# Second attention stage re-pipelined (three score bank pairs, transposes copied out by two engines), and the output sum kept in the saved-feature buffer

A Trainium2 kernel in raw Bass, reviewed for correctness before it was run.

## The reference

~~~python
import numpy as np
import jax
import jax.numpy as jnp
def _softmax(x, axis=-1):
    return jax.nn.softmax(x, axis=axis)
def _gelu(x):
    return jax.nn.gelu(x, approximate=True)
def _silu(x):
    return jax.nn.silu(x)
def _sigmoid(x):
    return jax.nn.sigmoid(x)
def _layernorm(x, axis=-1, eps=1e-05):
    m = jnp.mean(x, axis=axis, keepdims=True)
    v = jnp.var(x, axis=axis, keepdims=True)
    return (x - m) / jnp.sqrt(v + eps)
def _scatter_add(tgt, idx, src, axis=0):
    return tgt.at[idx].add(src)
def _segment_sum(src, seg, n):
    return jax.ops.segment_sum(src, seg, n)
kernel_name = 'mk_xattn_seq_d2_seqx_r4_9209bc'
def setup_inputs(seed: int=0):
    np.random.seed(seed)
    _w = jnp.asarray
    def _rec_inputs():
        import jax
        import jax.numpy as jnp
        _rk = jax.random.key(seed)
        x = 7.22e-05 + 1 * jax.random.normal(jax.random.fold_in(_rk, 1), (32, 256, 256), jnp.float32)
        _lenS = 256 - jax.random.randint(jax.random.fold_in(_rk, 7), (32,), 0, max(1, 256 // 4) + 1, jnp.int32)
        _lenS2 = 256 - jax.random.randint(jax.random.fold_in(_rk, 8), (32,), 0, max(1, 256 // 4) + 1, jnp.int32)
        _ctx_1024P = jax.random.normal(jax.random.fold_in(_rk, 11), (32, 16, 256), jnp.float32)
        _ctx_1024c = jax.random.dirichlet(jax.random.fold_in(_rk, 511), 0.3 * jnp.ones((16,), jnp.float32), (32, 256))
        _ctx_1024t = jnp.einsum('bsk,bkd->bsd', _ctx_1024c, _ctx_1024P)
        _ctx_1024t = _ctx_1024t * jax.lax.rsqrt(jnp.mean(jnp.square(_ctx_1024t)) + 1e-12) * 0.953939
        ctx_1024 = 4.13588e-05 + 0.999923 * (_ctx_1024t + 0.3 * jax.random.normal(jax.random.fold_in(_rk, 611), (32, 256, 256), jnp.float32))
        return (x, ctx_1024)
    x, ctx_1024 = _rec_inputs()
    def _L0_xattn_setup():
        import jax, jax.numpy as jnp
        import numpy as np
        NH = 16
        key = jax.random.key(seed)
        ks = jax.random.split(key, 5)
        B, N, D = (4, 512, 256)
        return {'tgt': jax.random.normal(ks[0], (B, N, D), dtype=jnp.float32), 'memory': jax.random.normal(ks[1], (B, N, D), dtype=jnp.float32), 'Wq': jax.random.normal(ks[2], (D, D), dtype=jnp.float32) * (1.0 / np.sqrt(D)), 'Wk': jax.random.normal(ks[3], (D, D), dtype=jnp.float32) * (1.0 / np.sqrt(D)), 'Wv': jax.random.normal(ks[4], (D, D), dtype=jnp.float32) * (1.0 / np.sqrt(D))}
    _L0_xattn_all = _L0_xattn_setup()
    _L0_xattn_in = {k: v for k, v in _L0_xattn_all.items() if k in ('Wq', 'Wk', 'Wv')}
    del _L0_xattn_all
    def _L1_xattn_setup():
        import jax, jax.numpy as jnp
        import numpy as np
        EMBED_DIM = 256
        LN_EPS = 1e-05
        def _layernorm(x, w, b):
            m = jnp.mean(x, axis=-1, keepdims=True)
            v = jnp.mean(jnp.square(x - m), axis=-1, keepdims=True)
            return (x - m) * jax.lax.rsqrt(v + LN_EPS) * w + b
        def _attention(q, k, v, scale):
            scores = jnp.einsum('bqd,bkd->bqk', q, k) * scale
            probs = jax.nn.softmax(scores, axis=-1)
            return jnp.einsum('bqk,bkd->bqd', probs, v)
        key = jax.random.key(seed)
        ks = jax.random.split(key, 16)
        B, SQ, SK, D, H = (8, 577, 13271, EMBED_DIM, 4)
        return {'input_features': jax.random.normal(ks[0], (B, SK, D), jnp.float32), 'query_feature': jax.random.normal(ks[1], (B, SQ, D), jnp.float32), 'norm1_w': jax.random.uniform(ks[2], (D,), jnp.float32, 0.5, 1.5), 'norm1_b': jax.random.normal(ks[3], (D,), jnp.float32) * 0.1, 'norm2_w': jax.random.uniform(ks[4], (D,), jnp.float32, 0.5, 1.5), 'norm2_b': jax.random.normal(ks[5], (D,), jnp.float32) * 0.1, 'norm3_w': jax.random.uniform(ks[6], (D,), jnp.float32, 0.5, 1.5), 'norm3_b': jax.random.normal(ks[7], (D,), jnp.float32) * 0.1, 'gamma1': jax.random.uniform(ks[8], (D,), jnp.float32, 0.5, 1.5), 'gamma2': jax.random.uniform(ks[9], (D,), jnp.float32, 0.5, 1.5), 'fc1_w': jax.random.normal(ks[10], (H, D), jnp.float32) * (1.0 / np.sqrt(D)), 'fc1_b': jax.random.normal(ks[11], (H,), jnp.float32) * 0.01, 'fc2_w': jax.random.normal(ks[12], (D, H), jnp.float32) * (1.0 / np.sqrt(H)), 'fc2_b': jax.random.normal(ks[13], (D,), jnp.float32) * 0.01}
    _L1_xattn_all = _L1_xattn_setup()
    _L1_xattn_in = {k: v for k, v in _L1_xattn_all.items() if k in ('norm1_w', 'norm1_b', 'norm2_w', 'norm2_b', 'norm3_w', 'norm3_b', 'gamma1', 'gamma2', 'fc1_w', 'fc1_b', 'fc2_w', 'fc2_b')}
    del _L1_xattn_all
    return {'x': x, 'ctx_1024': ctx_1024, 'L0_xattn_Wq': _L0_xattn_in['Wq'], 'L0_xattn_Wk': _L0_xattn_in['Wk'], 'L0_xattn_Wv': _L0_xattn_in['Wv'], 'L1_xattn_norm1_w': _L1_xattn_in['norm1_w'], 'L1_xattn_norm1_b': _L1_xattn_in['norm1_b'], 'L1_xattn_norm2_w': _L1_xattn_in['norm2_w'], 'L1_xattn_norm2_b': _L1_xattn_in['norm2_b'], 'L1_xattn_norm3_w': _L1_xattn_in['norm3_w'], 'L1_xattn_norm3_b': _L1_xattn_in['norm3_b'], 'L1_xattn_gamma1': _L1_xattn_in['gamma1'], 'L1_xattn_gamma2': _L1_xattn_in['gamma2'], 'L1_xattn_fc1_w': _L1_xattn_in['fc1_w'], 'L1_xattn_fc1_b': _L1_xattn_in['fc1_b'], 'L1_xattn_fc2_w': _L1_xattn_in['fc2_w'], 'L1_xattn_fc2_b': _L1_xattn_in['fc2_b']}
def reference(x, ctx_1024, L0_xattn_Wq, L0_xattn_Wk, L0_xattn_Wv, L1_xattn_norm1_w, L1_xattn_norm1_b, L1_xattn_norm2_w, L1_xattn_norm2_b, L1_xattn_norm3_w, L1_xattn_norm3_b, L1_xattn_gamma1, L1_xattn_gamma2, L1_xattn_fc1_w, L1_xattn_fc1_b, L1_xattn_fc2_w, L1_xattn_fc2_b):
    import jax
    import jax.numpy as jnp
    def _L0_xattn_ref(tgt, memory, Wq, Wk, Wv):
        import jax, jax.numpy as jnp
        import numpy as np
        NH = 16
        B, N, D = tgt.shape
        dk = D // NH
        scale = 1.0 / np.sqrt(dk)
        q = (tgt @ Wq.T).reshape(B, N, NH, dk).transpose(0, 2, 1, 3)
        k = (memory @ Wk.T).reshape(B, N, NH, dk).transpose(0, 2, 1, 3)
        v = (memory @ Wv.T).reshape(B, N, NH, dk).transpose(0, 2, 1, 3)
        scores = jnp.einsum('bhqd,bhkd->bhqk', q, k) * scale
        probs = jax.nn.softmax(scores, axis=-1)
        att = jnp.einsum('bhqk,bhkd->bhqd', probs, v)
        att = att.transpose(0, 2, 1, 3).reshape(B, N, D)
        tgt2 = att[0]
        return tgt + tgt2
    def _L1_xattn_ref(input_features, query_feature, norm1_w, norm1_b, norm2_w, norm2_b, norm3_w, norm3_b, gamma1, gamma2, fc1_w, fc1_b, fc2_w, fc2_b):
        import jax, jax.numpy as jnp
        import numpy as np
        EMBED_DIM = 256
        LN_EPS = 1e-05
        def _layernorm(x, w, b):
            m = jnp.mean(x, axis=-1, keepdims=True)
            v = jnp.mean(jnp.square(x - m), axis=-1, keepdims=True)
            return (x - m) * jax.lax.rsqrt(v + LN_EPS) * w + b
        def _attention(q, k, v, scale):
            scores = jnp.einsum('bqd,bkd->bqk', q, k) * scale
            probs = jax.nn.softmax(scores, axis=-1)
            return jnp.einsum('bqk,bkd->bqd', probs, v)
        scale = EMBED_DIM ** (-0.5)
        norm_X = _layernorm(input_features, norm1_w, norm1_b)
        norm_F_L = _layernorm(query_feature, norm2_w, norm2_b)
        attended = _attention(norm_F_L, norm_X, norm_X, scale)
        h = jax.nn.gelu(attended @ fc1_w.T + fc1_b, approximate=False)
        cross_attended = h @ fc2_w.T + fc2_b
        norm_cross = _layernorm(cross_attended, norm3_w, norm3_b)
        self_attended = _attention(norm_cross, norm_cross, norm_cross, scale)
        skip_connect = cross_attended + gamma1 * self_attended
        return norm_F_L + gamma2 * skip_connect
    x = _L0_xattn_ref(x, ctx_1024, L0_xattn_Wq, L0_xattn_Wk, L0_xattn_Wv)
    x = _L1_xattn_ref(ctx_1024, x, L1_xattn_norm1_w, L1_xattn_norm1_b, L1_xattn_norm2_w, L1_xattn_norm2_b, L1_xattn_norm3_w, L1_xattn_norm3_b, L1_xattn_gamma1, L1_xattn_gamma2, L1_xattn_fc1_w, L1_xattn_fc1_b, L1_xattn_fc2_w, L1_xattn_fc2_b)
    return x
_drawn_inputs = setup_inputs
def setup_inputs(seed=0):
    import zlib
    import numpy as np
    out = dict(_drawn_inputs(seed))
    spreads = {}
    factors = {'L1_xattn_fc1_b': 4.736}
    for name, (base, spread) in spreads.items():
        noise = np.random.default_rng([zlib.crc32(name.encode()), seed]).standard_normal(out[name].shape)
        drawn = base * np.exp(spread * noise) if base else spread * noise
        out[name] = jnp.asarray(drawn.astype(out[name].dtype))
    for name, factor in factors.items():
        out[name] = (out[name] * factor).astype(out[name].dtype)
    return out
~~~

## The kernel before

This version passed the check below.

Parts that the change does not touch are left out, as marked.

~~~python
from contextlib import ExitStack
import concourse.bass as bass
from concourse import mybir
F32 = mybir.dt.float32
BF16 = mybir.dt.bfloat16
I32 = mybir.dt.int32
ALU = mybir.AluOpType
ACT = mybir.ActivationFunctionType
AX = mybir.AxisListType
P = 128
B = 32
N = 256
D = 256
NT = N // P
DC = D // P
TILES = B * NT
NH = 16
DK = D // NH
H = 4
U = H + 2
EPS = 1e-5
VW = 32
SCALE1 = float(D) ** -0.5
RSQRT_SEED = float(0x5F3759DF)
NEWTON = 3
NCHAIN = 9 + 3 * NEWTON
SLOTS_L = ((0, 1, 3), (3, 1, 2), (5, 1, 1))
SLOTS_R = ((0, 3, 2), (1, 3, 2), (2, 1, 1))
QUADS = B // 4
SLOT = 64
SU = 6 * U
CO = 2 * H + 2
SC = 6 * CO
HP = [(8 * o + 2 * i + e, 8 * o + 2 * i + e + 2) for o in range(2) for e in range(2) for i in (0, 2)]
NHP = len(HP)
COLS = {}
# ... lines 37 to 41 left out
NPAR = _n
def build(nc, x, ctx, x0t, c0t, wqt, wkt, wvt, params, out):
    stack = ExitStack()
    def sb(name, shape, dt=F32):
        return stack.enter_context(nc.sbuf_tensor(name, shape, dt))
    def sem(name):
        return stack.enter_context(nc.semaphore(name))
    psum = stack.enter_context(nc.psum_tensor("psum", [P, 8 * 512], F32))
    bank = [psum[:, 512 * i:512 * (i + 1)] for i in range(8)]
    def tiles(ap, w=256):
        return ap[:, 0:2 * w].rearrange("p (a b) -> p a b", a=2)
    par = sb("par", [P, NPAR])
    ident = sb("ident", [P, P])
    identb = sb("identb", [P, P], BF16)
    sel = sb("sel", [2 * VW, NT * P], BF16)
    meanw = sb("meanw", [P, P])
    scalew = sb("scalew", [P, P])
# ... lines 59 to 61 left out
    kTm = sb("kTm", [P, 2, 2, N])
    v1 = sb("v1", [P, NT, NH, VW])
    hmax = sb("hmax", [P, 4, NT])
    hsum = sb("hsum", [P, NT, NH])
# ... lines 66 to 74 left out
    XT, FT = sb("XT", [P, 2, DC, N]), sb("FT", [P, 2, DC, N])
    Fall = sb("Fall", [P, B * DC * N])
    nmax = sb("nmax", [P, 2, NT])
    E = sb("E", [P, 2, NT * N])
    PT = sb("PT", [P, 2, NT * N])
    V1 = sb("V1", [P, 4, NT, H + 1])
    OA = sb("OA", [P, QUADS, NT, 4, H + 1])
    a5c = sb("a5c", [P, DC, H + 1])
    MT = sb("MT", [P, DC, U])
    prodQ = sb("prodQ", [P, DC, (H + 1) ** 2])
    prodK = sb("prodK", [P, DC, U * U])
    Q = sb("Q", [P, (H + 1) ** 2])
    K = sb("K", [P, U * U])
# ... lines 88 to 100 left out
    cutR = wkT[:, :, :].rearrange("p c d -> p (c d)")[:, 0:TILES * U].rearrange("p (t k) -> p t k", k=U)
    sU = sb("sU", [P, 2, TILES, SLOT], BF16)
    sC = sb("sC", [P, TILES, SLOT], BF16)
    co = sb("co", [P, TILES, CO])
    Rt = sb("Rt", [P, DC, CO])
    Rcut = sb("Rcut", [P, DC, CO])
    stR = sb("stR", [P, DC, 2, SLOT], BF16)
    RT = sb("RT", [P, DC * P], BF16)
    sT = sb("sT", [P, 2, 2 * NT * P], BF16)
    nm2 = sb("nm2", [P, 2, 2, VW], BF16)
    nm2T = sb("nm2T", [2 * VW, 2, P], BF16)
    PT2 = sb("PT2", [P, 4, 2, NT * N])
    big = PT2[:, :, :, :].rearrange("p a m n -> p (a m n)")
    o2T = wqT
    OB = sb("OB", [P, TILES, U])
    rB = sb("rB", [P, TILES])
    cT = sb("cT", [P, 2, NT * P], BF16)
    fin = sb("fin", [P, 4, DC * N])
    oT = fin[:, 0:2, :]
    def c_(name, i=None, w=None):
        a, b = COLS[name]
        return par[:, a:b] if i is None else par[:, a + i:a + i + 1]
    par_in, q_in, k_in, v_in = sem("par_in"), sem("q_in"), sem("k_in"), sem("v_in")
    consts = sem("consts")
    q_mm, k_mm, v_mm = sem("q_mm"), sem("k_mm"), sem("v_mm")
    qT_ok, kT_ok, v1_ok = sem("qT_ok"), sem("kT_ok"), sem("v1_ok")
    s0_mm, max0_ok, exp0_ok = sem("s0_mm"), sem("max0_ok"), sem("exp0_ok")
    p0_mm, o0_mm = sem("p0_mm"), sem("o0_mm")
    oT_ok = [sem("oT_first"), sem("oT_second")]
    ot_mm = sem("ot_mm")
    pt0_ok = [sem("pt0_even"), sem("pt0_odd")]
    hsum_ok, tgt2_ok = sem("hsum_ok"), sem("tgt2_ok")
    c_in = [sem(f"c_in{j}") for j in range(4)]
    x_in = [sem(f"x_in{j}") for j in range(4)]
    y_ok, bn_ok = sem("y_ok"), sem("bn_ok")
    stat_ok, z_ok = sem("stat_ok"), sem("z_ok")
    xt_mm, yt_mm, XT_ok, FT_ok = sem("xt_mm"), sem("yt_mm"), sem("XT_ok"), sem("FT_ok")
    f_saved = [sem(f"f_saved{j}") for j in range(2)]
    s_mm, v_mm1, max_ok, exp_ok = sem("s_mm"), sem("v_mm1"), sem("max_ok"), sem("exp_ok")
    V1_ok, p_mm, PT_ok, o_mm, o_saved = sem("V1_ok"), sem("p_mm"), sem("PT_ok"), sem("o_mm"), sem("o_saved")
    alg = sem("alg")
    mean_mm, qk_mm, gelu_ok = sem("mean_mm"), sem("qk_mm"), sem("gelu_ok")
    r_mm, rt_ok, zero_ok = sem("r_mm"), sem("rt_ok"), sem("zero_ok")
    st_mm, sT_ok, right_ok = sem("st_mm"), sem("sT_ok"), sem("right_ok")
    s2_mm, max2_ok, m_mm, m_ok, s2m_mm = sem("s2_mm"), sem("max2_ok"), sem("m_mm"), sem("m_ok"), sem("s2m_mm")
    exp2_ok, o2_mm, o2_saved = sem("exp2_ok"), sem("o2_mm"), sem("o2_saved")
    o2T_ok, back_mm = sem("o2T_ok"), sem("back_mm")
    ct_mm, cT_ok, f_mm, fin_ok = sem("ct_mm"), sem("cT_ok"), sem("f_mm"), sem("fin_ok")
    out_done = [sem(f"out_done{j}") for j in range(4)]
    x_d = x.rearrange("b (p t) d -> b p (t d)", t=NT)
    c_d = ctx.rearrange("b (p t) d -> b p (t d)", t=NT)
    out_d = out.rearrange("b p c n -> b p (c n)")
    def phase(eng, step, first, last, g0, g1):
        for i in range(first, 4 * g0):
            step(i, i % 4, i // 4)
        with eng.Fori(g0, g1) as g:
            for j in range(4):
                step(g * 4 + j, j, g)
        for i in range(4 * g1, last):
            step(i, i % 4, i // 4)
    PAIRS = B // 2
    def live(i, k):
        return not isinstance(i, int) or 0 <= i + k < B
    def later(i, k):
        return not isinstance(i, int) or i + k >= 0
    ALG = {}
    def slots(to, w, place):
        a, step, n = place
        return to[:, :, 0:6 * w].rearrange("p t (s k) -> p t s k", k=w)[:, :, a:a + step * (n - 1) + 1:step, :]
    def repeated(v, n):
        return v.unsqueeze(2).to_broadcast([P, v.shape[1], n, v.shape[2]])
    def EH(n):
        return E[:, n, :] if n < 2 else PT2[:, 0, n - 2, :]
    SBANK = ((bank[3], bank[4]), (bank[2], bank[7]))
    def couple(v, q, t, half):
        first = 8 * q + 4 * t + 2 * half
        return v[:, first:first + 2, :].rearrange("p m r -> p (m r)")
    block = stack.enter_context(nc.Block())
    @block.sync
    def _(sp):
        sp.dma_start(par[:, :], params).then_inc(par_in, 16)
        for dst, src, arrived in ((x0T, x0t, q_in), (wqT, wqt, q_in), (c0T, c0t, k_in), (wkT, wkt, k_in),
                                  (wvT, wvt, v_in)):
            sp.dma_start(dst[:, :, :], src).then_inc(arrived, 16)
        def step(i, j, g):
            if live(i, 6):
                slot = (j + 6) % 4
                if later(i, 2):
                    sp.wait_ge(z_ok, 4 * (i + 3))
                sp.dma_start(cN[:, slot, :], c_d[i + 6, :, :]).then_inc(c_in[slot], 16)
                sp.dma_start(xN[:, slot, :], x_d[i + 6, :, :]).then_inc(x_in[slot], 16)
            if live(i, 1):
                sp.wait_ge(FT_ok, 2 * (i + 2))
                sp.dma_start(Fall[:, bass.ds((i + 1) * (DC * N), DC * N)],
                             FT[:, (j + 1) % 2, :, :].rearrange("p c n -> p (c n)"))\
                    .then_inc(f_saved[(j + 1) % 2], 16)
        phase(sp, step, -6, B, 1, 6)
        for s in f_saved:
            sp.wait_ge(s, 16 * (B // 2))
        for b in range(B):
            sp.wait_ge(fin_ok, b + 1)
            sp.dma_start(out_d[b, :, :], fin[:, b % 4, :]).then_inc(out_done[b % 4], 16)
        for s in out_done:
            sp.wait_ge(s, 16 * (B // 4))
    @block.vector
    def _(dve):
        count = [0]
        def link(ins, name=None):
            ins.then_inc(alg, 1)
            count[0] += 1
            dve.wait_ge(alg, count[0])
            if name:
                ALG[name] = count[0]
        def left_cuts(v, left, to, w):
            link(dve.tensor_copy(slots(to, w, SLOTS_L[0]), repeated(v, 3)))
            link(dve.tensor_tensor(left, v, to[:, :, 0:w], ALU.subtract))
            link(dve.tensor_copy(slots(to, w, SLOTS_L[1]), repeated(left, 2)))
            link(dve.tensor_tensor(to[:, :, 5 * w:6 * w], left, to[:, :, 3 * w:4 * w], ALU.subtract))
        def right_cuts(v, left, to, w):
            link(dve.tensor_copy(slots(to, w, SLOTS_R[0]), repeated(v, 2)))
            link(dve.tensor_copy(to[:, :, 5 * w:6 * w], v))
# ... lines 222 to 242 left out
        for e, m in enumerate(("even", "odd")):
            dve.tensor_scalar(kTm[:, e, :, :], tiles(bank[1]), c_(m), None, ALU.mult).then_inc(kT_ok, 1)
        dve.wait_ge(qk_mm, 1)
        link(dve.tensor_copy(Q[:, :], bank[7][:, 0:(H + 1) ** 2]))
        link(dve.tensor_copy(K[:, :], bank[7][:, 64:64 + U * U]), "QK")
        for p in range(NHP + 1):
            if p < NHP:
# ... lines 250 to 252 left out
                for m in range(2):
                    dve.tensor_reduce(hmax[:, 2 * (p % 2) + m, :], tiles(SBANK[p % 2][m]), AX.X, ALU.max, negate=True)\
                        .then_inc(max0_ok, 1)
            if p >= 1:
# ... lines 257 to 260 left out
        dve.wait_ge(o0_mm, NHP)
        dve.tensor_copy(oT[:, 1, :], bank[1][:, :]).then_inc(oT_ok[1], 1)
        dve.wait_ge(ot_mm, 1)
        for t in range(NT):
# ... lines 265 to 271 left out
        def rsqrt(v, y, t, chain):
            chain(dve.tensor_scalar(y.bitcast(I32), v.bitcast(I32), 1, None, ALU.logical_shift_right))
            chain(dve.tensor_scalar(y.bitcast(I32), y.bitcast(I32), -1.0, RSQRT_SEED, ALU.mult, ALU.add))
            for _ in range(NEWTON):
                chain(dve.tensor_tensor(t, y, y, ALU.mult))
                chain(dve.scalar_tensor_tensor(t, t, -0.5, v, ALU.mult, ALU.mult))
                chain(dve.scalar_tensor_tensor(y, t, 1.5, y, ALU.add, ALU.mult))
        def output_operand(part):
            if part == 0:
                link(dve.tensor_tensor(g12[:, :], c_("g1"), c_("g2"), ALU.mult))
                for c in range(DC):
                    link(dve.tensor_scalar(Rt[:, c, 0:H], a5[:, c, 0:H], c_("g2", c), None, ALU.mult))
                    link(dve.tensor_scalar(Rt[:, c, H:CO], MT[:, c, :], g12[:, c:c + 1], None, ALU.mult))
                    link(dve.scalar_tensor_tensor(Rt[:, c, CO - 1:CO], a5[:, c, H:H + 1], c_("g2", c),
                                                  Rt[:, c, CO - 1:CO], ALU.mult, ALU.add))
                dve.wait_ge(zero_ok, 4)
            else:
                left_cuts(Rt[:, :, :], Rcut[:, :, :], stR[:, :, part - 1, :], CO)
                ALG["stR"] = count[0]
        def step(i, j, g):
            if isinstance(i, int) and 1 <= i <= 3:
                output_operand(i - 1)
            if live(i, 4):
# ... lines 295 to 300 left out
                if m == 1:
# ... lines 302 to 313 left out
                    inc(dve.tensor_tensor(apart, half[:, :, 1:2], half[:, :, 4:5], ALU.subtract))
                    inc(dve.tensor_tensor(total, half[:, :, 1:2], half[:, :, 4:5], ALU.add))
                    chain(dve.tensor_tensor(squares, half[:, :, 2:3], half[:, :, 5:6], ALU.add))
                    inc(dve.tensor_scalar(nmean[:, pr, :], mv[:, 0, :], -0.5, None, ALU.mult))
                    chain(dve.tensor_tensor(apart, apart, apart, ALU.mult))
                    chain(dve.scalar_tensor_tensor(vps[:, pr, :], mv[:, 1, :], D / 4.0, mv[:, 2, :], ALU.mult, ALU.add))
                    chain(dve.tensor_scalar(vps[:, pr, :], vps[:, pr, :], 1.0 / D, EPS, ALU.mult, ALU.add))
                    rsqrt(vps[:, pr, :], rstd[:, pr, :], nwt[:, pr, :], chain)
            if live(i, 0):
                dve.wait_ge(s_mm, i + 1)
                if later(i, -2):
                    dve.wait_ge(exp_ok, 2 * i - 2)
                dve.tensor_reduce(nmax[:, j % 2, :], tiles(bank[2 + j % 2]), AX.X, ALU.max, negate=True)\
                    .then_inc(max_ok, 1)
                dve.wait_ge(v_mm1, i + 1)
# ... lines 329 to 339 left out
        def spread(ap, w):
            return ap.unsqueeze(2).to_broadcast([P, TILES, w])
        def quadratic(dst, v, m, n):
            w = big[:, 0:TILES * n * n].rearrange("p (t j i) -> p t j i", t=TILES, j=n)
            link(dve.tensor_tensor(w, v.unsqueeze(2).to_broadcast([P, TILES, n, n]),
                                   m.rearrange("p (j i) -> p j i", j=n).unsqueeze(1).to_broadcast([P, TILES, n, n]),
                                   ALU.mult))
            link(dve.tensor_reduce(dst, w, AX.X, ALU.add))
        dve.wait_ge(o_saved, B)
        oa = OA[:, :, :, :, :].rearrange("p q t i k -> p (q t i) k")
        ut = u[:, :, :]
        link(dve.reciprocal(rA[:, :].unsqueeze(2), oa[:, :, H:H + 1]))
        link(dve.tensor_tensor(hpre[:, :, :], oa[:, :, 0:H], spread(rA[:, :], H), ALU.mult))
        link(dve.tensor_tensor(hpre[:, :, :], hpre[:, :, :], c_("fc1b").unsqueeze(1).to_broadcast([P, TILES, H]),
                               ALU.add), "hpre")
        dve.wait_ge(gelu_ok, 1)
        quadratic(W5[:, :, :], ha[:, :, :], Q[:, :], H + 1)
        link(dve.tensor_tensor(W5[:, :, :], W5[:, :, :], ha[:, :, :], ALU.mult))
        link(dve.tensor_reduce(var[:, :], W5[:, :, :], AX.X, ALU.add))
        link(dve.tensor_scalar(var[:, :], var[:, :], EPS, None, ALU.add))
        rsqrt(var[:, :], r3[:, :], t3[:, :], link)
        link(dve.tensor_tensor(ut[:, :, 0:H + 1], ha[:, :, :], spread(r3[:, :], H + 1), ALU.mult), "u")
        quadratic(uK[:, :, :], ut, K[:, :], U)
        dve.wait_ge(zero_ok, 8)
        left_cuts(uK[:, :, :], cut[:, :, 0:U], sU[:, 0, :, :], U)
        ALG["left"] = count[0]
        def maxima(p):
            r = p % 2
            dve.wait_ge(s2_mm, p + 1)
            if p >= 2:
                dve.wait_ge(m_mm, p - 1)
            dve.tensor_reduce(nm2[:, r, :, 0:NT], psum[:, 1024 * r:1024 * (r + 1)].rearrange("p (m t k) -> p m t k", m=2, t=NT),
                              AX.X, ALU.max, negate=True).then_inc(max2_ok, 1)
        def collected(q):
            dve.wait_ge(o2_mm, q + 1)
            if q >= 2:
                dve.wait_ge(back_mm, q - 1)
            dve.tensor_copy(o2T[:, q % 2, :], bank[6][:, 0:N]).then_inc(o2T_ok, 1)
        def returned(q):
            dve.wait_ge(back_mm, q + 1)
            dve.tensor_copy(OB[:, 8 * q:8 * (q + 1), :],
                            bank[7][:, 0:NT * P].rearrange("p (t k) -> p t k", k=VW)[:, :, 0:U]).then_inc(o2_saved, 1)
        for p in range(PAIRS):
            maxima(p)
            if p % 2 == 1 and p >= 3:
                collected((p - 3) // 2)
            if p % 2 == 0 and p >= 4:
                returned((p - 4) // 2)
        collected(QUADS - 1)
        returned(QUADS - 2)
        returned(QUADS - 1)
        dve.wait_ge(o2_saved, QUADS)
        ob = OB[:, :, :]
        link(dve.reciprocal(rB[:, :].unsqueeze(2), ob[:, :, U - 1:U]))
        link(dve.tensor_tensor(co[:, :, H:CO - 1], ob[:, :, 0:H + 1], spread(rB[:, :], H + 1), ALU.mult))
        link(dve.tensor_copy(co[:, :, 0:H], ha[:, :, 0:H]))
        right_cuts(co[:, :, :], cut[:, :, :], sC[:, :, :], CO)
        ALG["sC"] = count[0]
        for b in range(B):
            dve.wait_ge(f_mm, b + 1)
            if b >= 4:
                dve.wait_ge(out_done[b % 4], 16 * (b // 4))
            dve.tensor_tensor(fin[:, b % 4, :], bank[b % 4], Fall[:, b * (DC * N):(b + 1) * (DC * N)], ALU.add)\
                .then_inc(fin_ok, 1)
    @block.gpsimd
    def _(pool):
        pool.memset(ident[:, :], 0.0).then_inc(consts, 1)
        pool.memset(identb[:, :], 0.0).then_inc(consts, 1)
        pool.memset(sel[:, :], 0.0).then_inc(consts, 1)
        pool.wait_ge(consts, 3)
        pool.affine_select(out=ident[:, :], in_=ident[:, :], compare_op=ALU.not_equal, fill=1.0, base=0,
                           pattern=[[-1, P]], channel_multiplier=1).then_inc(consts, 1)
        pool.affine_select(out=identb[:, :], in_=identb[:, :], compare_op=ALU.not_equal, fill=1.0, base=0,
                           pattern=[[-1, P]], channel_multiplier=1).then_inc(consts, 1)
        for m in range(2):
            if m == 1:
                pool.wait_ge(consts, 6)
            pool.affine_select(out=sel[:, :], in_=sel[:, :], compare_op=ALU.not_equal, fill=1.0, base=-VW * m,
                               pattern=[[-1, NT], [0, P]], channel_multiplier=1).then_inc(consts, 1)
        pool.memset(meanw[:, :], 1.0 / D).then_inc(consts, 1)
        pool.memset(scalew[:, :], SCALE1).then_inc(consts, 1)
        pool.memset(v1[:, :, :, DK:DK + 1], 1.0).then_inc(consts, 1)
        pool.memset(V1[:, :, :, H:H + 1], 1.0).then_inc(consts, 1)
        pool.memset(v1[:, :, :, DK + 1:VW], 0.0).then_inc(consts, 1)
        pool.memset(ha[:, :, H:H + 1], 1.0).then_inc(zero_ok, 1)
        pool.memset(u[:, :, U - 1:U], 1.0).then_inc(zero_ok, 1)
        pool.memset(co[:, :, CO - 1:CO], 1.0).then_inc(zero_ok, 1)
        pool.memset(stR[:, :, :, :], 0.0).then_inc(zero_ok, 1)
        pool.memset(nm2[:, :, :, :], 0.0).then_inc(zero_ok, 1)
        for side in range(2):
            pool.memset(sU[:, side, :, SU:SLOT], 0.0).then_inc(zero_ok, 1)
        pool.memset(sC[:, :, SC:SLOT], 0.0).then_inc(zero_ok, 1)
        def step(i, j, g):
# ... lines 433 to 437 left out
            if live(i, 5):
                slot = (j + 5) % 4
                use = g * 4 + j + 5 - slot
                if isinstance(i, int) and i + 5 == 0:
                    pool.wait_ge(tgt2_ok, NT)
                pool.wait_ge(x_in[slot], use * 4 + 16)
                pool.tensor_tensor(xN[:, slot, :], xN[:, slot, :], tgt2[:, :, :].rearrange("p t d -> p (t d)"),
                                   ALU.add).then_inc(y_ok, 1)
            if live(i, 3):
                for t in range(2 * NT):
# ... lines 448 to 450 left out
                    pool.tensor_scalar(dst[:, zslot, cols], src[:, zslot, cols], nmean[:, pair, k:k + 1],
                                       rstd[:, pair, k:k + 1], ALU.add, ALU.mult).then_inc(z_ok, 1)
        phase(pool, step, -5, B, 1, 6)
        pool.wait_ge(alg, ALG["u"])
        pool.wait_ge(zero_ok, 8)
        to = sU[:, 1, :, :]
        def rlink(ins):
            ins.then_inc(right_ok, 1)
        rlink(pool.tensor_copy(slots(to, U, SLOTS_R[0]), repeated(u[:, :, :], 2)))
        rlink(pool.tensor_copy(to[:, :, 5 * U:6 * U], u[:, :, :]))
        pool.wait_ge(right_ok, 2)
        rlink(pool.tensor_tensor(cutR[:, :, :], u[:, :, :], to[:, :, 0:U], ALU.subtract))
        pool.wait_ge(right_ok, 3)
        rlink(pool.tensor_copy(slots(to, U, SLOTS_R[1]), repeated(cutR[:, :, :], 2)))
        pool.wait_ge(right_ok, 4)
        rlink(pool.tensor_tensor(to[:, :, 2 * U:3 * U], cutR[:, :, :], to[:, :, U:2 * U], ALU.subtract))
    @block.scalar
    def _(act):
        act.wait_ge(q_mm, 1)
        act.activation(qT[:, :, :], tiles(bank[0]), ACT.Copy, scale=float(DK) ** -0.5).then_inc(qT_ok, 1)
        act.wait_ge(v_mm, 1)
        act.wait_ge(consts, 10)
        for t in range(NT):
            act.activation(v1[:, t, :, 0:DK], bank[2][:, t * D:(t + 1) * D].rearrange("p (h k) -> p h k", h=NH),
                           ACT.Copy).then_inc(v1_ok, 1)
        for p in range(NHP + 1):
            if p == 6:
                act.wait_ge(o0_mm, NHP // 2)
                act.activation(oT[:, 0, :], bank[0][:, :], ACT.Copy).then_inc(oT_ok[0], 1)
            if p < NHP:
                for m in range(2):
# ... lines 482 to 485 left out
                    for t in range(NT):
                        act.activation(EH(n)[:, t * N:(t + 1) * N], SBANK[p % 2][m][:, t * N:(t + 1) * N], ACT.Exp,
                                       bias=hmax[:, n, t:t + 1]).then_inc(exp0_ok, 1)
            if p >= 1:
                act.wait_ge(p0_mm, 2 * p - 1)
                if p >= 2:
                    act.wait_ge(o0_mm, p - 1)
                act.activation(PT[:, 0, :], bank[5][:, :], ACT.Copy).then_inc(pt0_ok[0], 1)
        def step(i, j, g):
            n = (j + 1) % 2
            if live(i, 1):
                act.wait_ge(yt_mm, i + 2)
                if later(i, -1):
                    act.wait_ge(s_mm, i)
                    act.wait_ge(f_saved[n], (g * 4 + j + 1 - n) * 8)
                for c in range(DC):
                    act.activation(FT[:, n, c, :], bank[1][:, c * N:(c + 1) * N], ACT.Identity,
# ... lines 503 to 508 left out
            if live(i, 0):
# ... lines 510 to 512 left out
                for t in range(NT):
                    act.activation(E[:, j % 2, t * N:(t + 1) * N], bank[2 + j % 2][:, t * N:(t + 1) * N], ACT.Exp,
                                   bias=nmax[:, j % 2, t:t + 1]).then_inc(exp_ok, 1)
            if live(i, -1):
                act.wait_ge(p_mm, i)
                if later(i, -3):
                    act.wait_ge(o_mm, i - 2)
                act.activation(PT[:, n, :], bank[4 + n][:, :], ACT.Copy).then_inc(PT_ok, 1)
        phase(act, step, -1, B + 1, 1, 7)
        act.wait_ge(r_mm, 1)
        act.activation(RT[:, :], bank[5][:, 0:DC * P // 2].bitcast(BF16), ACT.Copy).then_inc(rt_ok, 1)
        act.wait_ge(alg, ALG["hpre"])
        act.activation(ha[:, :, 0:H], hpre[:, :, :], ACT.Gelu).then_inc(gelu_ok, 1)
        def turned(p):
            act.wait_ge(st_mm, p + 1)
            if p >= 2:
                act.wait_ge(s2_mm, p - 1)
            act.activation(sT[:, p % 2, :], bank[4][:, 0:NT * P].bitcast(BF16), ACT.Copy).then_inc(sT_ok, 1)
        def maxima_turned(p):
            act.wait_ge(m_mm, p + 1)
            if p >= 2:
                act.wait_ge(s2m_mm, p - 1)
            act.activation(nm2T[:, p % 2, :], bank[5][0:2 * VW, 0:P // 2].bitcast(BF16), ACT.Copy).then_inc(m_ok, 1)
        def weights(p):
            act.wait_ge(s2m_mm, p + 1)
            if p >= 4:
                act.wait_ge(o2_mm, p // 2 - 1)
            act.activation(PT2[:, p % 4, :, :].rearrange("p m n -> p (m n)"),
                           psum[:, 1024 * (p % 2):1024 * (p % 2 + 1)], ACT.Exp).then_inc(exp2_ok, 1)
        turned(0)
        turned(1)
        for p in range(PAIRS):
            maxima_turned(p)
            if p + 2 < PAIRS:
                turned(p + 2)
            weights(p)
        for p in range(PAIRS):
            act.wait_ge(ct_mm, p + 1)
            if p >= 2:
                act.wait_ge(f_mm, 2 * p - 2)
            act.activation(cT[:, p % 2, :], bank[4 + p % 2][:, 0:NT * P // 2].bitcast(BF16), ACT.Copy).then_inc(cT_ok, 1)
    @block.tensor
    def _(pe):
        pe.wait_ge(par_in, 16)
        pe.wait_ge(consts, 9)
        a5 = c_("a5").rearrange("p (c k) -> p c k", c=DC)
        for c in range(DC):
            last = pe.matmul(bank[6][:, 0:H + 1], meanw[:, :], a5[:, c, :], start=c == 0, stop=c == DC - 1)
        last.then_inc(mean_mm, 1)
        for arrived, n, w, src, b, done in ((q_in, 32, wqT, x0T, 0, q_mm), (k_in, 32, wkT, c0T, 1, k_mm)):
            pe.wait_ge(arrived, n)
            for o in range(2):
                for c in range(DC):
                    last = pe.matmul(bank[b][:, o * N:(o + 1) * N], w[:, c, o * P:(o + 1) * P], src[:, c, :],
# ... lines 567 to 583 left out
        for p in range(NHP + 2):
            if p < NHP:
                if p >= 2:
                    pe.wait_ge(exp0_ok, 4 * (p - 1))
                for t in range(NT):
                    for m, h in enumerate(HP[p]):
                        o, q, e = h // 8, 32 * ((h % 8) // 2), h % 2
                        last = pe.matmul(SBANK[p % 2][m][:, t * N:(t + 1) * N], qT[q:q + 32, o, t * P:(t + 1) * P],
                                         kTm[q:q + 32, e, o, :], start=True, stop=True)
                last.then_inc(s0_mm, 1)
            if 1 <= p <= NHP:
# ... lines 595 to 597 left out
                for m in range(2):
                    pe.wait_ge(exp0_ok, 4 * (p - 1) + 2 * (m + 1))
                    n = 2 * ((p - 1) % 2) + m
                    for k in range(NT):
                        for t in range(NT):
                            last = pe.transpose(bank[5 + m][:, k * N + t * P:k * N + (t + 1) * P],
                                                EH(n)[:, t * N + k * P:t * N + (k + 1) * P], ident[:, :])
                    last.then_inc(p0_mm, 1)
            if p >= 2:
# ... lines 607 to 610 left out
                for k in range(NT):
                    for m, h in enumerate(HP[p - 2]):
                        four, row = h // 4, VW * (h % 4)
                        last = pe.matmul(bank[four // 2][row:row + VW, (four % 2) * N:(four % 2 + 1) * N],
                                         v1[:, k, h, :], PT[:, m, k * N:(k + 1) * N],
                                         start=k == 0, stop=k == NT - 1, skip_group_check=True)
                last.then_inc(o0_mm, 1)
        for group in range(NH // 4):
            pe.wait_ge(oT_ok[group // 2], 1)
            for t in range(NT):
                last = pe.transpose(bank[5 + t][:, group * P:(group + 1) * P],
                                    oT[:, group // 2, (group % 2) * N + t * P:(group % 2) * N + (t + 1) * P], ident[:, :])
        last.then_inc(ot_mm, 1)
        fc1 = fc1s
        def step(i, j, g):
            n = (j + 1) % 2
            if live(i, 1):
# ... lines 628 to 631 left out
                for b, z, done in ((0, zc, xt_mm), (1, zy, yt_mm)):
                    for c in range(DC):
                        for t in range(NT):
                            last = pe.transpose(bank[b][:, c * N + t * P:c * N + (t + 1) * P],
                                                z[:, (j + 1) % 4, t * D + c * P:t * D + (c + 1) * P], ident[:, :])
                    last.then_inc(done, 1)
            if live(i, 0):
# ... lines 639 to 654 left out
            if live(i, -1):
# ... lines 656 to 658 left out
                for k in range(NT):
                    for t in range(NT):
                        last = pe.transpose(bank[4 + n][:, k * N + t * P:k * N + (t + 1) * P],
                                            E[:, n, t * N + k * P:t * N + (k + 1) * P], ident[:, :])
                last.then_inc(p_mm, 1)
            if live(i, -2):
# ... lines 665 to 669 left out
                    pe.wait_ge(alg, ALG["QK"])
                for t in range(NT):
                    for k in range(NT):
                        last = pe.matmul(bank[7][:, t * (H + 1):(t + 1) * (H + 1)],
                                         PT[:, j % 2, k * N + t * P:k * N + (t + 1) * P], V1[:, (j + 2) % 4, k, :],
                                         start=k == 0, stop=k == NT - 1)
                last.then_inc(o_mm, 1)
        phase(pe, step, -1, B + 2, 1, 7)
        pe.wait_ge(PT_ok, B)
        pe.wait_ge(alg, ALG["stR"])
        for c in range(DC):
            last = pe.transpose(bank[5][:, c * P // 2:(c + 1) * P // 2].bitcast(BF16),
                                stR[:, c, :, :].rearrange("p m r -> p (m r)"), identb[:, :])
        last.then_inc(r_mm, 1)
        pe.wait_ge(rt_ok, 1)
        def turn(p):
            if p >= 1:
                pe.wait_ge(sT_ok, p)
            for side in range(2):
                for t in range(NT):
                    k = (side * NT + t) * P // 2
                    last = pe.transpose(bank[4][:, k:k + P // 2].bitcast(BF16), couple(sU[:, side, :, :], p // 2, t, p % 2),
                                        identb[:, :])
            last.then_inc(st_mm, 1)
        def scores(p):
            pe.wait_ge(sT_ok, p + 1)
            if p >= 2:
                pe.wait_ge(exp2_ok, p - 1)
            for k in range(NT):
                for m in range(2):
                    rows = slice(SLOT * m, SLOT * m + SU)
                    last = pe.matmul(bank[2 * (p % 2) + m][:, k * N:(k + 1) * N],
                                     sT[rows, p % 2, k * P:(k + 1) * P], sT[rows, p % 2, NT * P:2 * NT * P],
                                     start=k == 0, stop=True, skip_group_check=True)
            last.then_inc(s2_mm, 1)
        def maxima_turn(p):
            pe.wait_ge(max2_ok, p + 1)
            if p >= 1:
                pe.wait_ge(m_ok, p)
            pe.transpose(bank[5][0:2 * VW, 0:P // 2].bitcast(BF16), nm2[:, p % 2, :, :].rearrange("p m r -> p (m r)"),
                         identb[:, :]).then_inc(m_mm, 1)
        def shift(p):
            pe.wait_ge(m_ok, p + 1)
            for t in range(NT):
                for m in range(2):
                    rows = slice(VW * m, VW * m + NT)
                    last = pe.matmul(tiles(bank[2 * (p % 2) + m])[:, :, t * P:(t + 1) * P],
                                     sel[rows, t * P:(t + 1) * P],
                                     nm2T[rows, p % 2, :].unsqueeze(1).to_broadcast([NT, NT, P]), start=False, stop=True,
                                     skip_group_check=True)
            last.then_inc(s2m_mm, 1)
        def attend(q):
            pe.wait_ge(exp2_ok, 2 * q + 2)
            if q >= 1:
                pe.wait_ge(o2T_ok, q)
            for k in range(NT):
                for i in range(4):
                    last = pe.matmul(bank[6][VW * i:VW * i + U, 0:N], u[:, 8 * q + 4 * k + i, :],
                                     PT2[:, (2 * q + i // 2) % 4, i % 2, k * N:(k + 1) * N], start=k == 0, stop=k == NT - 1,
                                     skip_group_check=True)
            last.then_inc(o2_mm, 1)
        def back(q):
            pe.wait_ge(o2T_ok, q + 1)
            if q >= 1:
                pe.wait_ge(o2_saved, q)
            for t in range(NT):
                last = pe.transpose(bank[7][:, t * P:(t + 1) * P], o2T[:, q % 2, t * P:(t + 1) * P], ident[:, :])
            last.then_inc(back_mm, 1)
        pe.wait_ge(alg, ALG["left"])
        pe.wait_ge(right_ok, 5)
        pe.wait_ge(zero_ok, 8)
        turn(0)
        scores(0)
        turn(1)
        scores(1)
        for p in range(PAIRS):
            maxima_turn(p)
            if p % 2 == 0 and p >= 2:
                attend(p // 2 - 1)
            if p + 2 < PAIRS:
                turn(p + 2)
            shift(p)
            if p % 2 == 1 and p >= 3:
                back((p - 3) // 2)
            if p + 2 < PAIRS:
                scores(p + 2)
        attend(QUADS - 1)
        back(QUADS - 1)
        def turn3(p):
            if p >= 2:
                pe.wait_ge(cT_ok, p - 1)
            for t in range(NT):
                last = pe.transpose(bank[4 + p % 2][:, t * P // 2:(t + 1) * P // 2].bitcast(BF16),
                                    couple(sC, p // 2, t, p % 2), identb[:, :])
            last.then_inc(ct_mm, 1)
        pe.wait_ge(alg, ALG["sC"])
        turn3(0)
        for p in range(PAIRS):
            if p + 1 < PAIRS:
                turn3(p + 1)
            pe.wait_ge(cT_ok, p + 1)
            for m in range(2):
                rows = slice(SLOT * m, SLOT * m + SC)
                if p >= 2:
                    pe.wait_ge(fin_ok, p * 2 + m - 3)
                for c in range(DC):
                    last = pe.matmul(bank[2 * (p % 2) + m][:, c * N:(c + 1) * N], RT[rows, c * P:(c + 1) * P],
                                     cT[rows, p % 2, :], start=True, stop=True)
                last.then_inc(f_mm, 1)
    stack.close()
def kernel(**inputs):
# ... lines 781 to 784 left out
    def columns(v):
        return v.reshape(DC, P, -1).transpose(1, 0, 2).reshape(P, -1)
    def by_feature(m):
        return m.T.reshape(DC, P, -1).transpose(1, 0, 2)
    def tokens(m):
        return m.reshape(P, NT, D).transpose(1, 0, 2).reshape(N, D)
    even = (np.arange(P) // DK % 2 == 0).astype(np.float32)
    pieces = {
# ... lines 793 to 809 left out
    args = [nc.dram_tensor(k, v.shape, mybir.dt.from_np(v.dtype), kind="ExternalInput").ap() for k, v in arrays.items()]
    args.append(nc.dram_tensor("out", (B, P, DC, N), F32, kind="ExternalOutput").ap())
    build(nc, *args)
    got = run_bass_kernel_spmd(nc, [arrays], core_ids=[0]).results[0]["out"]
    return got.reshape(B, P, DC, NT, P).transpose(0, 4, 3, 2, 1).reshape(B, N, D)
~~~

## The change

The second attention stage gets three PSUM bank pairs for scores instead of two, so the tensor engine can run further ahead of the row maxima and the exponentials. The operand transposes and the maxima transposes share bank 6, and the attended sums and their transposes back share bank 7. Copying turned operands out of PSUM is split between ScalarE (even pairs) and VectorE (odd pairs), each with its own semaphore. The last addition is done in place in `Fall`, which removes the four-slot `fin` ring and its waits on output DMAs.

~~~diff
--- before.py
+++ after.py
@@ -114,10 +114,9 @@
     o2T = wqT
     OB = sb("OB", [P, TILES, U])
     rB = sb("rB", [P, TILES])
     cT = sb("cT", [P, 2, NT * P], BF16)
-    fin = sb("fin", [P, 4, DC * N])
-    oT = fin[:, 0:2, :]
+    oT = sb("oT", [P, 2, DC * N])
     def c_(name, i=None, w=None):
         a, b = COLS[name]
         return par[:, a:b] if i is None else par[:, a + i:a + i + 1]
     par_in, q_in, k_in, v_in = sem("par_in"), sem("q_in"), sem("k_in"), sem("v_in")
@@ -140,14 +139,15 @@
     V1_ok, p_mm, PT_ok, o_mm, o_saved = sem("V1_ok"), sem("p_mm"), sem("PT_ok"), sem("o_mm"), sem("o_saved")
     alg = sem("alg")
     mean_mm, qk_mm, gelu_ok = sem("mean_mm"), sem("qk_mm"), sem("gelu_ok")
     r_mm, rt_ok, zero_ok = sem("r_mm"), sem("rt_ok"), sem("zero_ok")
-    st_mm, sT_ok, right_ok = sem("st_mm"), sem("sT_ok"), sem("right_ok")
+    st_mm, right_ok = sem("st_mm"), sem("right_ok")
+    sT_ok = [sem("sT_even"), sem("sT_odd")]
     s2_mm, max2_ok, m_mm, m_ok, s2m_mm = sem("s2_mm"), sem("max2_ok"), sem("m_mm"), sem("m_ok"), sem("s2m_mm")
     exp2_ok, o2_mm, o2_saved = sem("exp2_ok"), sem("o2_mm"), sem("o2_saved")
     o2T_ok, back_mm = sem("o2T_ok"), sem("back_mm")
     ct_mm, cT_ok, f_mm, fin_ok = sem("ct_mm"), sem("cT_ok"), sem("f_mm"), sem("fin_ok")
-    out_done = [sem(f"out_done{j}") for j in range(4)]
+    out_done = sem("out_done")
     x_d = x.rearrange("b (p t) d -> b p (t d)", t=NT)
     c_d = ctx.rearrange("b (p t) d -> b p (t d)", t=NT)
     out_d = out.rearrange("b p c n -> b p (c n)")
     def phase(eng, step, first, last, g0, g1):
@@ -171,8 +171,10 @@
         return v.unsqueeze(2).to_broadcast([P, v.shape[1], n, v.shape[2]])
     def EH(n):
         return E[:, n, :] if n < 2 else PT2[:, 0, n - 2, :]
     SBANK = ((bank[3], bank[4]), (bank[2], bank[7]))
+    def scored(p):
+        return psum[:, 1024 * (p % 3):1024 * (p % 3 + 1)]
     def couple(v, q, t, half):
         first = 8 * q + 4 * t + 2 * half
         return v[:, first:first + 2, :].rearrange("p m r -> p (m r)")
     block = stack.enter_context(nc.Block())
@@ -198,11 +200,10 @@
         for s in f_saved:
             sp.wait_ge(s, 16 * (B // 2))
         for b in range(B):
             sp.wait_ge(fin_ok, b + 1)
-            sp.dma_start(out_d[b, :, :], fin[:, b % 4, :]).then_inc(out_done[b % 4], 16)
-        for s in out_done:
-            sp.wait_ge(s, 16 * (B // 4))
+            sp.dma_start(out_d[b, :, :], Fall[:, b * (DC * N):(b + 1) * (DC * N)]).then_inc(out_done, 16)
+        sp.wait_ge(out_done, 16 * B)
     @block.vector
     def _(dve):
         count = [0]
         def link(ins, name=None):
@@ -363,45 +364,51 @@
         dve.wait_ge(zero_ok, 8)
         left_cuts(uK[:, :, :], cut[:, :, 0:U], sU[:, 0, :, :], U)
         ALG["left"] = count[0]
         def maxima(p):
-            r = p % 2
             dve.wait_ge(s2_mm, p + 1)
             if p >= 2:
                 dve.wait_ge(m_mm, p - 1)
-            dve.tensor_reduce(nm2[:, r, :, 0:NT], psum[:, 1024 * r:1024 * (r + 1)].rearrange("p (m t k) -> p m t k", m=2, t=NT),
-                              AX.X, ALU.max, negate=True).then_inc(max2_ok, 1)
+            dve.tensor_reduce(nm2[:, p % 2, :, 0:NT], scored(p).rearrange("p (m t k) -> p m t k", m=2, t=NT), AX.X,
+                              ALU.max, negate=True).then_inc(max2_ok, 1)
+        def turned(p):
+            dve.wait_ge(st_mm, p + 1)
+            if p >= 2:
+                dve.wait_ge(s2_mm, p - 1)
+            dve.tensor_copy(sT[:, 1, :], bank[6][:, 0:NT * P].bitcast(BF16)).then_inc(sT_ok[1], 1)
         def collected(q):
             dve.wait_ge(o2_mm, q + 1)
             if q >= 2:
                 dve.wait_ge(back_mm, q - 1)
-            dve.tensor_copy(o2T[:, q % 2, :], bank[6][:, 0:N]).then_inc(o2T_ok, 1)
+            dve.tensor_copy(o2T[:, q % 2, :], bank[7][:, 0:N]).then_inc(o2T_ok, 1)
         def returned(q):
             dve.wait_ge(back_mm, q + 1)
             dve.tensor_copy(OB[:, 8 * q:8 * (q + 1), :],
-                            bank[7][:, 0:NT * P].rearrange("p (t k) -> p t k", k=VW)[:, :, 0:U]).then_inc(o2_saved, 1)
-        for p in range(PAIRS):
-            maxima(p)
-            if p % 2 == 1 and p >= 3:
-                collected((p - 3) // 2)
+                            bank[7][:, N:N + NT * P].rearrange("p (t k) -> p t k", k=VW)[:, :, 0:U]).then_inc(o2_saved, 1)
+        turned(1)
+        for p in range(PAIRS + 3):
             if p % 2 == 0 and p >= 4:
-                returned((p - 4) // 2)
-        collected(QUADS - 1)
-        returned(QUADS - 2)
+                collected((p - 4) // 2)
+            if p % 2 == 1 and p >= 5:
+                returned((p - 5) // 2)
+            if p < PAIRS:
+                maxima(p)
+            if p % 2 == 0 and 2 <= p < PAIRS - 1:
+                turned(p + 1)
         returned(QUADS - 1)
         dve.wait_ge(o2_saved, QUADS)
         ob = OB[:, :, :]
         link(dve.reciprocal(rB[:, :].unsqueeze(2), ob[:, :, U - 1:U]))
         link(dve.tensor_tensor(co[:, :, H:CO - 1], ob[:, :, 0:H + 1], spread(rB[:, :], H + 1), ALU.mult))
         link(dve.tensor_copy(co[:, :, 0:H], ha[:, :, 0:H]))
         right_cuts(co[:, :, :], cut[:, :, :], sC[:, :, :], CO)
         ALG["sC"] = count[0]
+        for s in f_saved:
+            dve.wait_ge(s, 16 * (B // 2))
         for b in range(B):
+            own = Fall[:, b * (DC * N):(b + 1) * (DC * N)]
             dve.wait_ge(f_mm, b + 1)
-            if b >= 4:
-                dve.wait_ge(out_done[b % 4], 16 * (b // 4))
-            dve.tensor_tensor(fin[:, b % 4, :], bank[b % 4], Fall[:, b * (DC * N):(b + 1) * (DC * N)], ALU.add)\
-                .then_inc(fin_ok, 1)
+            dve.tensor_tensor(own, bank[b % 4], own, ALU.add).then_inc(fin_ok, 1)
     @block.gpsimd
     def _(pool):
         pool.memset(ident[:, :], 0.0).then_inc(consts, 1)
         pool.memset(identb[:, :], 0.0).then_inc(consts, 1)
@@ -526,27 +533,29 @@
         def turned(p):
             act.wait_ge(st_mm, p + 1)
             if p >= 2:
                 act.wait_ge(s2_mm, p - 1)
-            act.activation(sT[:, p % 2, :], bank[4][:, 0:NT * P].bitcast(BF16), ACT.Copy).then_inc(sT_ok, 1)
+            act.activation(sT[:, 0, :], bank[6][:, 0:NT * P].bitcast(BF16), ACT.Copy).then_inc(sT_ok[0], 1)
         def maxima_turned(p):
             act.wait_ge(m_mm, p + 1)
             if p >= 2:
                 act.wait_ge(s2m_mm, p - 1)
-            act.activation(nm2T[:, p % 2, :], bank[5][0:2 * VW, 0:P // 2].bitcast(BF16), ACT.Copy).then_inc(m_ok, 1)
+            act.activation(nm2T[:, p % 2, :], bank[6][0:2 * VW, NT * P:NT * P + P // 2].bitcast(BF16), ACT.Copy).then_inc(m_ok, 1)
         def weights(p):
             act.wait_ge(s2m_mm, p + 1)
             if p >= 4:
                 act.wait_ge(o2_mm, p // 2 - 1)
             act.activation(PT2[:, p % 4, :, :].rearrange("p m n -> p (m n)"),
-                           psum[:, 1024 * (p % 2):1024 * (p % 2 + 1)], ACT.Exp).then_inc(exp2_ok, 1)
+                           scored(p), ACT.Exp).then_inc(exp2_ok, 1)
         turned(0)
-        turned(1)
+        turned(2)
+        maxima_turned(0)
         for p in range(PAIRS):
-            maxima_turned(p)
-            if p + 2 < PAIRS:
-                turned(p + 2)
+            if p + 1 < PAIRS:
+                maxima_turned(p + 1)
             weights(p)
+            if p % 2 == 1 and p + 3 < PAIRS:
+                turned(p + 3)
         for p in range(PAIRS):
             act.wait_ge(ct_mm, p + 1)
             if p >= 2:
                 act.wait_ge(f_mm, 2 * p - 2)
@@ -683,79 +692,83 @@
         last.then_inc(r_mm, 1)
         pe.wait_ge(rt_ok, 1)
         def turn(p):
             if p >= 1:
-                pe.wait_ge(sT_ok, p)
+                pe.wait_ge(sT_ok[(p - 1) % 2], (p + 1) // 2)
+            if p >= 3:
+                pe.wait_ge(m_ok, p - 1)
             for side in range(2):
                 for t in range(NT):
                     k = (side * NT + t) * P // 2
-                    last = pe.transpose(bank[4][:, k:k + P // 2].bitcast(BF16), couple(sU[:, side, :, :], p // 2, t, p % 2),
+                    last = pe.transpose(bank[6][:, k:k + P // 2].bitcast(BF16), couple(sU[:, side, :, :], p // 2, t, p % 2),
                                         identb[:, :])
             last.then_inc(st_mm, 1)
         def scores(p):
-            pe.wait_ge(sT_ok, p + 1)
-            if p >= 2:
-                pe.wait_ge(exp2_ok, p - 1)
+            pe.wait_ge(sT_ok[p % 2], p // 2 + 1)
+            if p >= 3:
+                pe.wait_ge(exp2_ok, p - 2)
             for k in range(NT):
                 for m in range(2):
                     rows = slice(SLOT * m, SLOT * m + SU)
-                    last = pe.matmul(bank[2 * (p % 2) + m][:, k * N:(k + 1) * N],
+                    last = pe.matmul(bank[2 * (p % 3) + m][:, k * N:(k + 1) * N],
                                      sT[rows, p % 2, k * P:(k + 1) * P], sT[rows, p % 2, NT * P:2 * NT * P],
                                      start=k == 0, stop=True, skip_group_check=True)
             last.then_inc(s2_mm, 1)
         def maxima_turn(p):
             pe.wait_ge(max2_ok, p + 1)
-            if p >= 1:
-                pe.wait_ge(m_ok, p)
-            pe.transpose(bank[5][0:2 * VW, 0:P // 2].bitcast(BF16), nm2[:, p % 2, :, :].rearrange("p m r -> p (m r)"),
+            k = min(max(p + 1, 2), PAIRS - 1)
+            pe.wait_ge(sT_ok[k % 2], k // 2 + 1)
+            pe.wait_ge(sT_ok[(k - 1) % 2], (k - 1) // 2 + 1)
+            pe.transpose(bank[6][0:2 * VW, NT * P:NT * P + P // 2].bitcast(BF16), nm2[:, p % 2, :, :].rearrange("p m r -> p (m r)"),
                          identb[:, :]).then_inc(m_mm, 1)
         def shift(p):
             pe.wait_ge(m_ok, p + 1)
             for t in range(NT):
                 for m in range(2):
                     rows = slice(VW * m, VW * m + NT)
-                    last = pe.matmul(tiles(bank[2 * (p % 2) + m])[:, :, t * P:(t + 1) * P],
+                    last = pe.matmul(tiles(bank[2 * (p % 3) + m])[:, :, t * P:(t + 1) * P],
                                      sel[rows, t * P:(t + 1) * P],
                                      nm2T[rows, p % 2, :].unsqueeze(1).to_broadcast([NT, NT, P]), start=False, stop=True,
                                      skip_group_check=True)
             last.then_inc(s2m_mm, 1)
         def attend(q):
             pe.wait_ge(exp2_ok, 2 * q + 2)
             if q >= 1:
-                pe.wait_ge(o2T_ok, q)
+                pe.wait_ge(o2_saved, q)
             for k in range(NT):
                 for i in range(4):
-                    last = pe.matmul(bank[6][VW * i:VW * i + U, 0:N], u[:, 8 * q + 4 * k + i, :],
+                    last = pe.matmul(bank[7][VW * i:VW * i + U, 0:N], u[:, 8 * q + 4 * k + i, :],
                                      PT2[:, (2 * q + i // 2) % 4, i % 2, k * N:(k + 1) * N], start=k == 0, stop=k == NT - 1,
                                      skip_group_check=True)
             last.then_inc(o2_mm, 1)
         def back(q):
             pe.wait_ge(o2T_ok, q + 1)
-            if q >= 1:
-                pe.wait_ge(o2_saved, q)
             for t in range(NT):
-                last = pe.transpose(bank[7][:, t * P:(t + 1) * P], o2T[:, q % 2, t * P:(t + 1) * P], ident[:, :])
+                last = pe.transpose(bank[7][:, N + t * P:N + (t + 1) * P], o2T[:, q % 2, t * P:(t + 1) * P], ident[:, :])
             last.then_inc(back_mm, 1)
         pe.wait_ge(alg, ALG["left"])
         pe.wait_ge(right_ok, 5)
         pe.wait_ge(zero_ok, 8)
         turn(0)
         scores(0)
         turn(1)
         scores(1)
-        for p in range(PAIRS):
-            maxima_turn(p)
+        turn(2)
+        maxima_turn(0)
+        shift(0)
+        for p in range(PAIRS + 2):
+            if p + 1 < PAIRS:
+                maxima_turn(p + 1)
             if p % 2 == 0 and p >= 2:
                 attend(p // 2 - 1)
-            if p + 2 < PAIRS:
-                turn(p + 2)
-            shift(p)
             if p % 2 == 1 and p >= 3:
                 back((p - 3) // 2)
             if p + 2 < PAIRS:
                 scores(p + 2)
-        attend(QUADS - 1)
-        back(QUADS - 1)
+            if p + 1 < PAIRS:
+                shift(p + 1)
+            if p + 3 < PAIRS:
+                turn(p + 3)
         def turn3(p):
             if p >= 2:
                 pe.wait_ge(cT_ok, p - 1)
             for t in range(NT):
~~~

## The check

The check is the build for the chip, then a run in the instruction-level simulator with its race detector on. The run must end, and the outputs must be finite and agree with the reference within bounds. The ways it can end:

A. it passes
B. a data race: two accesses to the same memory (SBUF, PSUM or DRAM) that nothing orders, a PSUM bank conflict among them
C. a semaphore race: a wait that different increments can meet, or an increment or clear that is not ordered with a wait and can change what the wait sees
D. deadlock or hang: instructions wait on each other for ever, whether the build finds the cycle, the simulator stops, or the run times out
E. NaN or inf turns up in an output or on the way
F. wrong values: finite, but they differ from the reference by more than the check allows
G. a read of memory that was never written or still holds another tile's data, or an access out of bounds
H. the build refuses the kernel: no space, an operand or instruction that the hardware rules do not allow, or a check of the builder such as low-precision accumulation
I. the chip stops the program with an error

## The review, before the run

**Bank 6, the most crowded place.** It holds `turn` (columns 0–255) and `maxima_turn` (256–319). ACT and DVE both read it, so every access must be serial, reads against reads included.
- PE order is turn 0, 1, 2, maxima_turn 0 and 1, turn 3, maxima_turn 2, turn 4, and so on.
- `turn(p)` waits `sT_ok[(p - 1) % 2] >= (p + 1) // 2`, which is exactly the copy of turn p-1. From p=3 it also waits `m_ok >= p - 1`, the copy of maxima_turn(p-2), the last one issued before it.
- `maxima_turn(p)` runs when turns up to p+1 are issued (2 for p=0, 15 at the end). `k = min(max(p + 1, 2), PAIRS - 1)` names that turn, and both parities are waited for. The previous maxima copy is covered because `shift(p-1)` already waited `m_ok >= p`.
- No ACT read can therefore overlap a DVE read or a PE write there.

**Score banks 0–5.** `scores(p)` writes pair p%3 and waits `exp2_ok >= p - 2`, so `weights(p-3)` is done. The chain maxima → maxima_turn → `m_ok` → `shift` → `s2m_mm` → `weights` orders the rest. Only `scores(p+1)`, in another pair, comes between `scores(p)` and `shift(p)`. The written bits set by `scores` therefore survive until `start=False` accumulates.

**Bank 7.** `attend(q)` waits `o2_saved >= q` (`returned(q-1)` done). `back(q)` waits `o2T_ok >= q + 1` (`collected(q)` done). Each accumulation group closes before a transpose touches the bank. `collected` reads all 128 partitions although `attend` writes only 6 per quadrant. The other rows hold finite layer-0 scores, since `SBANK[1][1]` is bank 7 over 512 columns. They land in columns that `[:, :, 0:U]` drops.

**SBUF buffers.**
- `sT`: `turned(p)` waits `s2_mm >= p - 1`, so `scores(p-2)` has read the slot.
- `nm2`, `nm2T`, `PT2`, `o2T`: their depths and waits are unchanged and still fit. `weights(p)` needs `attend(p//2-2)`, which is what `o2_mm >= p // 2 - 1` says.

**Trip counts.** ACT does turned 0, 2, then 4 to 14 from odd p. DVE does 1, then 3 to 15 from even p: eight each. `collected` runs at p=4..18 for q 0..7. `returned` runs at p=5..17 for q 0..6, plus the last one outside the loop. `attend` runs at p=2..16 and `back` at p=3..17, eight each.

**Deadlock.** PE trip p needs `maxima(p+1)` on DVE. That sits behind a `collected` or `returned` whose PE producer is in trip p-1. Even `turned(p+2)` sits on ACT after `weights(p-1)`, fed by the shift in trip p-2. Odd `turned(p+2)` sits on DVE trip p+1, fed by turn and scores of trip p-1. In the prologue, turn(2) needs only DVE's turned(1), and ACT's turned(2) comes before maxima_turned(0), matching PE order. In the tail, attend(7) waits for returned(6), which needs back(6) from PE trip 15. No cycle.

**Output path.** The old `out_done` waits also ordered DVE behind SP's `f_saved` waits for the late batches. Removing them would expose `Fall`, but the change adds `dve.wait_ge(s, 16 * (B // 2))` for both semaphores. In-place add uses identical access patterns, one PSUM input, and a slice written once. SP waits `fin_ok` before each store. A single `out_done` is safe because its only wait is for the full total, 16·32 = 512.

**Final banks.** turn3 in banks 4–5 and the last matmuls in 0–3 start after `ALG["sC"]`, which follows every `attend` and hence all 16 exponentials. `fin_ok` still guards bank reuse four batches later.

**Space, dtypes, numerics.** SBUF use shrinks by 4 KiB per partition. The DVE copy reads bf16 from PSUM, which the Trainium skill's "PSUM — Partial Sum Buffer" page allows, and writes SBUF. The arithmetic is unchanged.

The least trusted place is bank 6 with its three kinds of reader; the counts above close it.

Chances: A 88%, B 4%, C 2%, D 2%, E 1%, F 1%, G 1%, H 1%, I 0%.

Forecast: A.

## The result

The version passed the check. It also gave the right result on a Trainium2 chip.

## An earlier try

An earlier version of this change deadlocked:

~~~text
DeadlockException: Deadlock detected!
simulate(): machine quiescent with 8 timeline(s) still parked — deadlock:
  core 0 I-1002: parked on SemWait { wait: SyncWait { sync_type: semaphore, id: 161, ant_name: Some("s2_mm"), wait_mode: sem_ge_imm, wait_value: Some(3), wait_reg: None }, receive_overhead_ns: 11 }
  core 0 I-1697: parked on SemWait { wait: SyncWait { sync_type: semaphore, id: 163, ant_name: Some("m_mm"), wait_mode: sem_ge_imm, wait_value: Some(2), wait_reg: None }, receive_overhead_ns: 8 }
  core 0 I-1699: parked on DeviceAcquire { device: Engine { engine: Activation, component: WAIT_STAGE }, role: OTHER, parts: DeviceParts { mask: 65535, mode: 0 } }
  core 0 I-1701: parked on DeviceAcquire { device: Engine { engine: Activation, component: WAIT_STAGE }, role: OTHER, parts: DeviceParts { mask: 65535, mode: 0 } }
  core 0 I-220: parked on SemWait { wait: SyncWait { sync_type: semaphore, id: 174, ant_name: Some("fin_ok"), wait_mode: sem_ge_imm, wait_value: Some(1), wait_reg: None }, receive_overhead_ns: 0 }
[cut]
~~~

From that version to this one:

~~~diff
--- before.py
+++ after.py
@@ -709,19 +709,19 @@
             for k in range(NT):
                 for m in range(2):
                     rows = slice(SLOT * m, SLOT * m + SU)
                     last = pe.matmul(bank[2 * (p % 3) + m][:, k * N:(k + 1) * N],
                                      sT[rows, p % 2, k * P:(k + 1) * P], sT[rows, p % 2, NT * P:2 * NT * P],
                                      start=k == 0, stop=True, skip_group_check=True)
             last.then_inc(s2_mm, 1)
         def maxima_turn(p):
             pe.wait_ge(max2_ok, p + 1)
-            k = min(p + 2, PAIRS - 1)
+            k = min(max(p + 1, 2), PAIRS - 1)
             pe.wait_ge(sT_ok[k % 2], k // 2 + 1)
             pe.wait_ge(sT_ok[(k - 1) % 2], (k - 1) // 2 + 1)
             pe.transpose(bank[6][0:2 * VW, NT * P:NT * P + P // 2].bitcast(BF16), nm2[:, p % 2, :, :].rearrange("p m r -> p (m r)"),
                          identb[:, :]).then_inc(m_mm, 1)
         def shift(p):
             pe.wait_ge(m_ok, p + 1)
             for t in range(NT):
                 for m in range(2):
                     rows = slice(VW * m, VW * m + NT)
~~~

## Why

**Bank 6: the earlier try decides.** The only printed difference is the `k` line in `maxima_turn`. Trip 0 of the tensor engine's `range(PAIRS + 2)` loop issues, in code order, `maxima_turn(1)`, `scores(2)`, `shift(1)`, `turn(3)`.

With `k = min(p + 2, PAIRS - 1)`, `maxima_turn(1)` had k=3. It waited `sT_ok[1] >= 2`, the copy `turned(3)`. That copy needs `turn(3)`, which comes after `maxima_turn(1)` on the same engine. On VectorE, `turned(3)` also stands after `maxima(2)`, which waits for `scores(2)`, likewise after `maxima_turn(1)`.

So `maxima_turn(1)` waited for work queued behind itself. The printed values fit: `s2_mm` at 3 is the wait of `maxima(2)`, and `m_mm` at 2 is ScalarE's `maxima_turned(1)`. The tensor engine's own wait is not among the printed lines.

With `k = min(max(p + 1, 2), PAIRS - 1)`, `maxima_turn(1)` has k=2 and waits for `turned(2)` and `turned(1)`, whose turns are in the prologue. In general `maxima_turn(p+1)` runs in trip p, when the last turn issued is p+2 (15 at the end), and k is exactly that. The clamp to 2 serves `maxima_turn(0)`, where turn 2 is already out.

The opposite slip, k one lower, would let `maxima_turn(2)` write bank 6 while VectorE's `turned(3)` reads it. `scores(3)` waits for that copy, but only later in the trip. That is a bank conflict by reading (not run).

Other waits on this bank repeat each other. `shift(p+1)` waits `m_ok >= p+2` just before `turn(p+3)` waits for the same count. The second `sT_ok` wait in `maxima_turn` repeats the one made by `turn(k)`. In the loop the load rests on the first wait with k and on the `m_ok` wait in `shift`.

**Score banks.** `scores(p)` writes pair p%3 and waits `exp2_ok >= p - 2`, so `weights(p-3)` has finished with the pair. Keeping the old `p - 1` would cost overlap only, since `weights(p-2)` is fed by a shift already issued (not run). One lower than now would let the scores overwrite a pair still being read (not run). Between `scores(p)` and `shift(p)` the only writes to score banks, `shift(p-1)` and `scores(p+1)`, go to the other pairs, so the written bits survive for `start=False`.

**Bank 7.** It now holds both the attended sums and their transposes. `attend(q)` therefore waits `o2_saved >= q` instead of `o2T_ok`. Keeping `o2T_ok` would have let the last one, `attend(7)`, write the bank while `returned(6)` reads its other half (not run). For q from 1 to 6, `maxima_turn(2q+3)` just ahead of `attend(q)` already waits for a `maxima` that VectorE runs after `returned(q-1)`.

**`Fall`.** ScalarE's waits before reusing an `FT` slot cover the early saves, but no slot reuse covers the last two batches. The new `dve.wait_ge(s, 16 * (B // 2))` does. Without it VectorE could read those slices before the DMA landed (not run). `sp.wait_ge(fin_ok, b + 1)` orders each store after its in-place sum. The shared `out_done` is waited for only at its full total of 512; the skill page "DMA: Bandwidth & Descriptors" says intermediate counts do not tell which bytes have landed.

**Not settled.** One change was tried both ways. No run leaves out the `f_saved` waits, the `m_ok` wait in `turn` or the `o2_saved` wait, so their necessity or redundancy rests on reading.

## On a chip

The version was also run on a Trainium2 chip and gave the right result. In general a simulator pass leaves chip timing open: the skill page "PSUM — Partial Sum Buffer" says the chip does not arbitrate same-bank, same-quadrant accesses by two engines, and reports an error with mostly wrong data. One right result does not by itself prove every ordering; that rests on the code's waits.

## The review in hindsight

The forecast was right. The step that decided it listed the tensor engine's order and compared the index with it: "`maxima_turn(p)` runs when turns up to p+1 are issued (2 for p=0, 15 at the end)". The earlier try, whose k was one too high for `maxima_turn(1)`, fails exactly that comparison. The deadlock paragraph then placed the producers it named for trip p in trip p-1 or earlier, which is what the earlier try violated.

Two statements are inexact. The review said that only `scores(p+1)` comes between `scores(p)` and `shift(p)`; from p=1 on `shift(p-1)` does too, also in another pair, so the written bits still survive. The review also said the unwritten rows of bank 7 "hold finite layer-0 scores". The first 2·(H+1) columns were rewritten later, by the matmuls into `bank[7][:, t * (H + 1):(t + 1) * (H + 1)]` in `step`. They are still written and finite, and the rows end in columns that `[:, :, 0:U]` drops, so nothing changes.

It also listed the `m_ok` wait in `turn`. That was right, though in the loop `shift` has just waited for the same count.

## What to carry to other kernels

When a software pipeline is reordered, list each engine's instructions in code order and check every computed wait target against the last producer already issued at that point. A target past that producer waits for work queued behind the waiter, and the engine stops, as in the earlier try. By the skill page on PSUM, accesses by two engines to different columns of one bank and quadrant still collide, so when uses by several engines are packed into one bank and quadrant, order all of them, reads by two engines included.
